# A change to a kernel

A Trainium2 kernel in Tile. Each change is traced through the code before it is run; then its result is given, and at the end why.

## The inputs

From the reference program:

~~~python
kernel_name = 'mk_conv_seq_d4_conv_nhwc64_106bd7'
~~~

The reference program's inputs, by name, type and shape:

~~~text
x: float32 [4, 64, 64, 64]
L0_conv_Wq: float32 [64, 64]
L0_conv_bq: float32 [64]
L0_conv_Wk: float32 [64, 64]
L0_conv_bk: float32 [64]
L0_conv_Wv: float32 [64, 64]
L0_conv_bv: float32 [64]
L0_conv_gamma: float32 [1]
L1_conv_ln1_g: float32 [64]
L1_conv_ln1_b: float32 [64]
L1_conv_pw1_w: float32 [64, 256]
L1_conv_pw1_b: float32 [256]
L1_conv_dw_w: float32 [3, 3, 1, 256]
L1_conv_dw_b: float32 [256]
L1_conv_sca_w: float32 [128, 128]
L1_conv_sca_b: float32 [128]
L1_conv_pw2_w: float32 [128, 64]
L1_conv_pw2_b: float32 [64]
L1_conv_beta: float32 [1, 1, 1, 64]
L1_conv_ln2_g: float32 [64]
L1_conv_ln2_b: float32 [64]
L1_conv_pw3_w: float32 [64, 256]
L1_conv_pw3_b: float32 [256]
L1_conv_pw4_w: float32 [128, 64]
L1_conv_pw4_b: float32 [64]
L1_conv_gamma: float32 [1, 1, 1, 64]
L3_conv_g_W: float32 [64, 32]
L3_conv_g_b: float32 [32]
L3_conv_phi_W: float32 [64, 32]
L3_conv_phi_b: float32 [32]
L3_conv_theta_W: float32 [64, 32]
L3_conv_theta_b: float32 [32]
L3_conv_w_W: float32 [32, 64]
L3_conv_w_b: float32 [64]
L3_conv_gamma: float32 [64]
L3_conv_beta: float32 [64]
~~~

## The kernel

This version passes the check below. Parts that the changes do not touch are left out, as marked.

~~~python
from contextlib import ExitStack
import concourse.bass as bass
import concourse.tile as tile
from concourse import mybir
from concourse.masks import make_identity
from concourse._compat import with_exitstack
F32 = mybir.dt.float32
AF = mybir.ActivationFunctionType
ALU = mybir.AluOpType
AX = mybir.AxisListType
PSUM = bass.MemoryType.PSUM
@with_exitstack
def general_path(ctx: ExitStack, tc: tile.TileContext, a: dict, out: bass.AP):
    nc = tc.nc
    B, H, W, C = a["x"].shape
    N = H * W
    assert (B, H, W, C) == (4, 64, 64, 64)
    EPS1, EPS3 = 1e-6, 1e-3
    const = ctx.enter_context(tc.tile_pool(name="const", bufs=1))
    keep = ctx.enter_context(tc.tile_pool(name="keep", bufs=1))
    big = ctx.enter_context(tc.tile_pool(name="big", bufs=3))
    xp = ctx.enter_context(tc.tile_pool(name="xp", bufs=3))
    wk = ctx.enter_context(tc.tile_pool(name="wk", bufs=8))
    vp = ctx.enter_context(tc.tile_pool(name="vp", bufs=1))
    sm = ctx.enter_context(tc.tile_pool(name="sm", bufs=3))
    pp = ctx.enter_context(tc.tile_pool(name="pp", bufs=2, space=PSUM))
    pa = ctx.enter_context(tc.tile_pool(name="pa", bufs=2, space=PSUM))
    def new_ps():
        return pp.tile([128, 1024], F32, tag="ps", name="ps")
    def new_acc():
        return pa.tile([128, 1024], F32, tag="acc", name="acc")
    def new_wk():
        return wk.tile([128, 1024], F32, tag="wk", name="wk")
    def new_big():
        return big.tile([128, 66 * 66], F32, tag="big", name="big")
    def new_x():
        return xp.tile([128, 32 * 65], F32, tag="x", name="x")[:, 0:2048]
    def new_xp():
        t = xp.tile([128, 32 * 65], F32, tag="x", name="x")
        return t.rearrange("p (w h) -> p w h", h=65)
# ... lines 41 to 43 left out
    xr = keep.tile([128, 2, N], F32, name="xr")
    wy = keep.tile([128, 2, W, C], F32, name="wy")
# ... lines 46 to 50 left out
    ident = const.tile([128, 128], F32, name="ident")
    make_identity(nc, ident)
    jmat = const.tile([128, 128], F32, name="jmat")
# ... lines 54 to 56 left out
    cmat = const.tile([128, 128], F32, name="cmat")
    nc.vector.tensor_sub(cmat, ident, jmat)
    bnmat = const.tile([128, 128], F32, name="bnmat")
    nc.gpsimd.memset(bnmat, 1.0 / (B * N))
    ones = const.tile([128, 64], F32, name="ones")
    nc.gpsimd.memset(ones, 1.0)
    eps1 = const.tile([128, 1], F32, name="eps1")
    nc.gpsimd.memset(eps1, EPS1)
    eps3 = const.tile([128, 1], F32, name="eps3")
# ... lines 66 to 83 left out
    rows = const.tile([n_rows, 128], F32, name="rows")
# ... lines 85 to 97 left out
    vec = const.tile([128, n_rows], F32, name="vec")
    ps = new_ps()
# ... lines 100 to 104 left out
    def V(nm, i=0, lo=0, hi=128):
        k = col[nm] + i
        return vec[lo:hi, k : k + 1]
    gam0 = const.tile([128, 1], F32, name="gam0")
# ... lines 109 to 111 left out
    def bcast_rows(nm):
        n = a[nm].shape[0]
        t = const.tile([128, n], F32, name="bc_" + nm)
        nc.gpsimd.dma_start(
            out=t, in_=a[nm].rearrange("(o n) -> o n", o=1).to_broadcast([128, n])
        )
        return t
# ... lines 119 to 123 left out
    def load2(nm):
        n = a[nm].shape[1]
        t = const.tile([128, n], F32, name="w_" + nm)
        for d in range(2):
            nc.gpsimd.dma_start(out=t[64 * d : 64 * d + 64, :], in_=a[nm])
        return t
# ... lines 130 to 133 left out
    def doubled(nm):
        n = a[nm].shape[1]
        t = const.tile([128, 2, 64], F32, name="d_" + nm)
        if n < 64:
            nc.gpsimd.memset(t, 0.0)
        for d in range(2):
            for e in range(2):
                nc.gpsimd.dma_start(out=t[64 * d : 64 * d + 64, e, 0:n], in_=a[nm])
        return t.rearrange("p e n -> p (e n)")
# ... lines 143 to 146 left out
    sca = const.tile([128, 128], F32, name="sca")
    nc.gpsimd.dma_start(out=sca, in_=a["L1_conv_sca_w"])
    pw2 = const.tile([128, C], F32, name="pw2")
    nc.gpsimd.dma_start(out=pw2, in_=a["L1_conv_pw2_w"])
    pw4 = const.tile([128, C], F32, name="pw4")
    nc.gpsimd.dma_start(out=pw4, in_=a["L1_conv_pw4_w"])
    www = const.tile([128, 65], F32, name="www")
# ... lines 154 to 157 left out
    diag = const.tile([128, 9, 128], F32, name="diag")
    for k in range(9):
        nc.vector.tensor_scalar_mul(diag[:, k, :], ident, V("L1_conv_dw_w", 2 * k))
    pwb = const.tile([128, 2, 2], F32, name="pwb")
# ... lines 162 to 164 left out
        ps = new_ps()
# ... lines 166 to 168 left out
    resb = const.tile([128, 2], F32, name="resb")
    nc.vector.tensor_mul(resb[:, 0:1], V("L1_conv_pw2_b"), V("L1_conv_beta"))
    nc.vector.tensor_mul(resb[:, 1:2], V("L1_conv_pw4_b"), V("L1_conv_gamma"))
    def load_x(bp):
        xs = [new_x(), new_x()]
        for g in range(4):
            ps = new_ps()
            for i in range(8):
                nc.tensor.transpose(
                    ps[:, bass.ts(i, 128)], xr[:, bp, bass.ts(8 * g + i, 128)], ident
                )
            v = ps.rearrange("p (i b h) -> p i b h", i=8, b=2)
            for i, copy in enumerate((nc.vector.tensor_copy, nc.scalar.copy)):
                dst = xs[i][:, bass.ts(g, 512)].rearrange("p (i h) -> p i h", h=H)
                copy(dst, v[:, :, i, :])
        return xs
    def tok(x, s, j):
        if len(x.shape) == 3:
            return x[64 * s : 64 * s + 64, bass.ts(j, 8), 0:64]
        return x[64 * s : 64 * s + 64, bass.ts(j, 512)]
    def layer0(x):
# ... lines 190 to 198 left out
        v = vp.tile([128, 32, C], F32, tag="v", name="v")
# ... lines 200 to 214 left out
        acc = [new_acc(), new_acc()]
        before = None
        for t in range(33):
            now = None
            if t < 32:
                e = [new_wk() for _ in range(4)]
                nmx = sm.tile([128, 4], F32, tag="nmx", name="nmx")
                sums = sm.tile([128, 4], F32, tag="sums", name="sums")
                vq = sm.tile([128, 4, C], F32, tag="vq", name="vq")
# ... lines 224 to 248 left out
            if now:
                nm = sm.tile([128, 1], F32, tag="nm", name="nm")
                nc.vector.tensor_reduce(nm, nmx, AX.X, ALU.min)
                wr = sm.tile([128, 4], F32, tag="wr", name="wr")
                act(wr, nmx, AF.Exp, bias=nm, scale=-1.0)
                tot = sm.tile([128, 1], F32, tag="tot", name="tot")
                prod = sm.tile([128, 4], F32, tag="prod", name="prod")
                stt(prod, sums, 1.0, wr, ALU.mult, ALU.mult, accum_out=tot)
                rec = sm.tile([128, 1], F32, tag="rec", name="rec")
# ... lines 258 to 268 left out
    def norm(x, g):
        y = new_xp()
        for j in range(4):
            ps = new_ps()
            xs = x[:, bass.ts(j, 512)]
            mm(ps[:, 0:512], cmat, xs, start=True, stop=True)
            t = new_wk()
            act(t[:, 0:512], ps[:, 0:512], AF.Square)
            mm(ps[:, 512:1024], jmat, t[:, 0:512], start=True, stop=True)
            act(t[:, 512:1024], ps[:, 512:1024], AF.Sqrt, bias=eps1)
            nc.vector.reciprocal(t[:, 0:512], t[:, 512:1024])
            stt(
                y[:, bass.ts(j, 8), 0:64],
                ps[:, 0:512].rearrange("p (w h) -> p w h", h=H),
                g,
                t[:, 0:512].rearrange("p (w h) -> p w h", h=H),
                ALU.mult,
                ALU.mult,
            )
        return y
    def layer1(x):
# ... lines 290 to 316 left out
        ysum = sm.tile([128, 4], F32, tag="ysum", name="ysum")
        for j in range(4):
# ... lines 319 to 338 left out
            stt(
# ... lines 340 to 342 left out
                y2,
                ALU.add,
                ALU.mult,
                accum_out=ysum[:, j : j + 1],
            )
        ytot = sm.tile([128, 1], F32, tag="ytot", name="ytot")
        nc.vector.tensor_reduce(ytot, ysum, AX.X, ALU.add)
        ps = new_ps()
        mm(ps[:, 0:1], sca, ytot, start=True, stop=True)
        ch = sm.tile([128, 1], F32, tag="ch", name="ch")
        nc.vector.tensor_scalar(ch, ps[:, 0:1], 1.0 / N, V("L1_conv_sca_b"), ALU.mult, ALU.add)
        pw2s = sm.tile([128, C], F32, tag="pw2s", name="pw2s")
        nc.vector.tensor_scalar_mul(pw2s, pw2, ch)
        for j in range(4):
# ... lines 357 to 366 left out
            t = new_wk()
            act(t[:, 0:512], ps[:, 0:512], AF.Identity, bias=resb[:, 0:1], scale=V("L1_conv_beta"))
            xs = x[:, bass.ts(j, 512)]
            nc.vector.tensor_add(xs, xs, t[:, 0:512])
        z = norm(x, V("L1_conv_ln2_g"))
        for j in range(4):
            t = new_wk()
            u = new_wk()
            for s in range(2):
# ... lines 376 to 385 left out
                act(t[:, cols], ps[:, 0:512], AF.Identity, bias=pwb[:, 1, 0:1])
                stt(u[:, cols], ps[:, 512:1024], pwb[:, 1, 1:2], t[:, cols], ALU.add, ALU.mult)
            ps = new_ps()
            for s in range(2):
                mm(ps[64 * s : 64 * s + 64, 0:512], pw4, u[:, bass.ts(s, 512)], start=True, stop=True)
            act(t[:, 0:512], ps[:, 0:512], AF.Identity, bias=resb[:, 1:2], scale=V("L1_conv_gamma"))
            nc.vector.tensor_add(
                z[:, bass.ts(j, 8), 0:64],
# ... lines 394 to 397 left out
    def neg_max(nmr, lhs, rhs, chunks):
        mx = sm.tile([128, 8, 4], F32, tag="mx", name="mx")
# ... lines 400 to 405 left out
        nm = sm.tile([128, 8], F32, tag="nm8", name="nm8")
        nc.vector.tensor_reduce(nm, mx, AX.X, ALU.max, negate=True)
        ps = new_ps()
        nc.tensor.transpose(ps[0:8, 0:128], nm, ident)
        nc.vector.tensor_copy(nmr, ps[0:8, 0:128])
    def layer2(x, b):
        bp, p0 = b // 2, 64 * (b % 2)
        nc.gpsimd.memset(x[:, :, 64:65], 1.0)
        ko, qm = new_big(), new_big()
        nc.gpsimd.memset(ko[64:65, 0:N], 1.0)
        for g in range(4):
            ps = new_ps()
            for i in range(8):
                nc.tensor.transpose(ps[0:64, bass.ts(i, 128)], x[:, 8 * g + i, 0:64], ident)
            nc.vector.tensor_copy(ko[0:64, bass.ts(g, 1024)], ps[0:64, :])
            nc.scalar.copy(qm[0:64, bass.ts(g, 1024)], ps[0:64, :])
        def maxima(ib):
            nmr = sm.tile([8, 128], F32, tag="nmr", name="nmr")
            neg_max(
                nmr,
                lambda r, ic: ko[0:64, bass.ts(ic, 128)],
                lambda r, jc: ko[0:64, bass.ts(jc, 512)],
                range(8 * ib, 8 * ib + 8),
            )
            nc.sync.dma_start(
                out=qm[64:65, bass.ts(ib, 1024)].rearrange("o (t n) -> o t n", t=8), in_=nmr
            )
        maxima(0)
        for ib in range(4):
            if ib < 3:
                maxima(ib + 1)
            acc = new_acc()
            before = None
            for jc in range(33):
                now = None
                if jc < 32:
                    ps = new_ps()
# ... lines 443 to 453 left out
                if before:
                    jb, eb = before
                    for r in range(2):
                        mm(
                            acc[0:65, bass.ts(r, 512)],
                            x[:, jb, :],
                            eb[:, bass.ts(r, 512)],
# ... lines 461 to 464 left out
            o = new_wk()
            nc.vector.tensor_copy(o[0:65, :], acc[0:65, :])
            ps = new_ps()
            for r in range(2):
# ... lines 469 to 480 left out
    def layer3(b):
        bp, p0 = b // 2, 64 * (b % 2)
        x = new_x()
        for g in range(2):
            ps = new_ps()
            for i in range(16):
                nc.tensor.transpose(
                    ps[:, bass.ts(i, 64)],
                    xr[p0 : p0 + 64, bp, bass.ts(16 * g + i, 128)],
                    ident[p0 : p0 + 64, p0 : p0 + 64],
                )
            nc.vector.tensor_copy(x[:, 1024 * g : 1024 * g + 512], ps[:, 0:512])
            nc.scalar.copy(x[:, 1024 * g + 512 : 1024 * g + 1024], ps[:, 512:1024])
        th, ph = new_big(), new_big()
        for s in range(2):
            for j in range(4):
# ... lines 497 to 500 left out
                nc.vector.tensor_scalar_add(th[:, cols], ps[:, 0:512], V("L3_conv_theta_b"))
                act(ph[:, cols], ps[:, 512:1024], AF.Identity, bias=V("L3_conv_phi_b"))
        gx = vp.tile([128, 32, 33], F32, tag="gx", name="gx")
        nc.gpsimd.memset(gx[:, :, 32:33], 1.0)
# ... lines 505 to 519 left out
        def maxima(nb):
            nmr = sm.tile([8, 128], F32, tag="nmr", name="nmr")
            neg_max(
                nmr,
                lambda r, ic: th[64 * r : 64 * r + 32, bass.ts(ic, 128)],
                lambda r, jc: ph[64 * r : 64 * r + 32, bass.ts(jc, 512)],
                range(8 * nb, 8 * nb + 8),
            )
# ... lines 528 to 534 left out
        for nb in range(4):
            if nb < 3:
                maxima(nb + 1)
            acc = new_acc()
            before = None
            for mc in range(33):
                now = None
                if mc < 32:
                    ps = new_ps()
                    for r in range(2):
                        rows_ = slice(64 * r, 64 * r + 33)
                        mm(
                            ps[:, bass.ts(r, 512)],
                            ph[rows_, bass.ts(mc, 128)],
                            th[rows_, bass.ts(2 * nb + r, 512)],
                            start=True,
# ... lines 551 to 555 left out
                if before:
                    mb, eb = before
                    for r in range(2):
                        mm(
                            acc[64 * r : 64 * r + 33, bass.ts(r, 512)],
                            gx[:, mb, :],
                            eb[:, bass.ts(r, 512)],
# ... lines 563 to 567 left out
            for r in range(2):
                rows_ = slice(64 * r, 64 * r + 33)
                nc.vector.tensor_copy(y[rows_, 0:512], acc[rows_, bass.ts(r, 512)])
            for r in range(2):
                rows_ = slice(64 * r, 64 * r + 33)
# ... lines 573 to 576 left out
                rec = sm.tile([128, 8], F32, tag="rec8", name="rec8")[p0 : p0 + 64, :]
# ... lines 578 to 583 left out
                )
    xs = None
    for b in range(B):
        if b % 2 == 0:
# ... lines 588 to 592 left out
    def channel_mean(src):
        ps = new_ps()
        for bp in range(2):
            part = sm.tile([128, C], F32, tag="part", name="part")
            nc.vector.tensor_reduce(part, src(bp).rearrange("p w c -> p c w"), AX.X, ALU.add)
            mm(ps[:, 0:C], bnmat, part, start=bp == 0, stop=bp == 1)
        return ps[:, 0:C]
    mean = const.tile([128, C], F32, name="mean")
    nc.vector.tensor_copy(mean, channel_mean(lambda bp: wy[:, bp]))
    def squares(bp):
        nc.vector.tensor_sub(wy[:, bp], wy[:, bp], mean.unsqueeze(1).to_broadcast([128, W, C]))
        t = new_big()[:, 0:N].rearrange("p (w c) -> p w c", c=C)
        act(t, wy[:, bp], AF.Square)
        return t
    scale = const.tile([128, C], F32, name="scale")
    act(scale, channel_mean(squares), AF.Sqrt, bias=eps3)
    nc.vector.reciprocal(scale, scale)
    nc.vector.tensor_mul(scale, scale, gam3)
    for bp in range(2):
        dst = out[2 * bp : 2 * bp + 2].rearrange("b h w c -> (b h) (w c)")
        for g in range(4):
# ... lines 614 to 616 left out
            nc.gpsimd.tensor_add(xv, xv, bet3.unsqueeze(1).to_broadcast([128, 16, C]))
            nc.vector.tensor_mul(wvv, wvv, scale.unsqueeze(1).to_broadcast([128, 16, C]))
            nc.vector.tensor_add(xv, xv, wvv)
            nc.sync.dma_start(out=dst[:, cols], in_=xr[:, bp, cols])
SHIFT0, SHIFT2 = -38.0, -80.0
LO, HI = 1e-26, 1e26
@with_exitstack
def fast_path(ctx: ExitStack, tc: tile.TileContext, a: dict, out: bass.AP, bad):
    nc = tc.nc
    B, H, W, C = a["x"].shape
    N = H * W
    assert (B, H, W, C) == (4, 64, 64, 64)
    EPS1, EPS3 = 1e-6, 1e-3
    const = ctx.enter_context(tc.tile_pool(name="const", bufs=1))
    keep = ctx.enter_context(tc.tile_pool(name="keep", bufs=1))
    big = ctx.enter_context(tc.tile_pool(name="big", bufs=5))
    ep = ctx.enter_context(tc.tile_pool(name="ep", bufs=6))
    tp = ctx.enter_context(tc.tile_pool(name="tp", bufs=2))
    xn = ctx.enter_context(tc.tile_pool(name="xn", bufs=1))
    sm = ctx.enter_context(tc.tile_pool(name="sm", bufs=2))
    pp = ctx.enter_context(tc.tile_pool(name="pp", bufs=3, space=PSUM))
    pa = ctx.enter_context(tc.tile_pool(name="pa", bufs=2, space=PSUM))
    PW = 65
    def new_ps(name="ps"):
        return pp.tile([128, 1024], F32, tag="ps", name=name)
    def new_acc(name="acc"):
        return pa.tile([128, 512], F32, tag="acc", name=name)
    def new_e(name="e"):
        return ep.tile([128, 2048], F32, tag="e", name=name)
    def new_t(name="t"):
        return tp.tile([128, 1024], F32, tag="t", name=name)
    def new_big(name):
        return big.tile([128, 4096], F32, tag="big", name=name)
    def new_pad(name="pad"):
        return big.tile([128, 66 * PW + 2], F32, tag="pad", name=name, bufs=1)
    mm = nc.tensor.matmul
    act = nc.scalar.activation
    stt = nc.vector.scalar_tensor_tensor
    X = keep.tile([128, B, 2048], F32, name="X")
    by_rows = "h (q p w) c -> p h q (w c)"
    rows_x = []
    for b in range(B):
        if b % 2 == 0:
            both = new_big("xr")
        t = both[:, bass.ts(b % 2, 2048)].rearrange("p (q n) -> p q n", n=128)
        src = a["x"][b].rearrange(by_rows, p=2, w=2)
        for g in range(2):
            for p in range(2):
                nc.sync.dma_start(
                    out=t[64 * p : 64 * p + 64, bass.ts(g, 8)], in_=src[p, :, bass.ts(g, 8)]
                )
        rows_x.append(t)
    ident = const.tile([128, 128], F32, name="ident")
    make_identity(nc, ident)
    cmat = const.tile([128, 128], F32, name="cmat")
    nc.gpsimd.memset(cmat, 0.0)
    sel = new_t("sel")[:, 0:128]
    nc.gpsimd.memset(sel, 0.0)
    for s in range(2):
        nc.gpsimd.memset(cmat[64 * s : 64 * s + 64, 64 * s : 64 * s + 64], -1.0 / C)
        nc.gpsimd.memset(sel[64 * s : 64 * s + 64, s:128:32], 1.0)
    nc.vector.tensor_add(cmat, cmat, ident)
    jsel = const.tile([128, 32], F32, name="jsel")
    nc.vector.tensor_scalar_mul(jsel, sel[:, 0:32], 1.0 / C)
    bsel = const.tile([128, 128], F32, name="bsel")
    ps = new_ps()
    nc.tensor.transpose(ps[:, 0:128], sel, ident)
    nc.vector.tensor_copy(bsel, ps[:, 0:128])
    eps1 = const.tile([128, 1], F32, name="eps1")
    nc.gpsimd.memset(eps1, EPS1)
    eps3 = const.tile([128, 1], F32, name="eps3")
    nc.gpsimd.memset(eps3, EPS3)
    ones = const.tile([128, 64], F32, name="ones")
    nc.gpsimd.memset(ones, 1.0)
    def blocks(nm, weight, n_out, places, width):
        t = const.tile([128, width], F32, name=nm)
        nc.gpsimd.memset(t, 0.0)
        for s, o in places:
            nc.gpsimd.dma_start(out=t[64 * s : 64 * s + 64, o : o + n_out], in_=a[weight])
        return t
# ... lines 697 to 708 left out
    for nm in names64 + names32 + names128:
        v = a[nm]
        if len(v.shape) == 4:
            v = v.rearrange("x y z c -> (x y z c)")
        flat[nm] = v
        col[nm] = n_rows
        n_rows += v.shape[0] // 128 if nm in names128 else 1
    rows = new_t("rows")[0:n_rows, 0:128]
    for nm in names128:
        r = flat[nm].shape[0] // 128
# ... lines 719 to 727 left out
    vec = const.tile([128, n_rows], F32, name="vec")
    ps = new_ps()
    nc.tensor.transpose(ps[:, :n_rows], rows, ident[:n_rows, :n_rows])
    nc.vector.tensor_copy(vec, ps[:, :n_rows])
    def V(nm, i=0, lo=0, hi=128):
        k = col[nm] + i
        return vec[lo:hi, k : k + 1]
    gam0 = const.tile([128, 1], F32, name="gam0")
# ... lines 736 to 738 left out
    def bcast_rows(nm):
        n = a[nm].shape[0]
        t = const.tile([128, n], F32, name="bc_" + nm)
        nc.gpsimd.dma_start(
            out=t, in_=a[nm].rearrange("(o n) -> o n", o=1).to_broadcast([128, n])
        )
        return t
# ... lines 746 to 748 left out
    sca = const.tile([128, 128], F32, name="sca")
    nc.gpsimd.dma_start(out=sca, in_=a["L1_conv_sca_w"])
    pw2 = const.tile([128, C], F32, name="pw2")
    nc.gpsimd.dma_start(out=pw2, in_=a["L1_conv_pw2_w"])
    pw3 = blocks("pw3", "L1_conv_pw3_w", 256, [(0, 0), (1, 0)], 256)
    pw4 = const.tile([128, C], F32, name="pw4")
# ... lines 755 to 762 left out
    for jj in range(2):
        t = const.tile([128, 128], F32, name=f"wo{jj}")
        nc.gpsimd.memset(t, 0.0)
        for s in range(2):
            p = 64 * s + 32 * jj
            nc.gpsimd.dma_start(out=t[p : p + 32, 64 * s : 64 * s + 64], in_=a["L3_conv_w_W"])
        wo.append(t)
    pwb = const.tile([128, 2, 2], F32, name="pwb")
    for i, (w_, sh, bi) in enumerate(
        ((pw1, "L1_conv_ln1_b", "L1_conv_pw1_b"), (pw3, "L1_conv_ln2_b", "L1_conv_pw3_b"))
    ):
        ps = new_ps()
# ... lines 775 to 777 left out
    resb = const.tile([128, 2], F32, name="resb")
    nc.vector.tensor_mul(resb[:, 0:1], V("L1_conv_pw2_b"), V("L1_conv_beta"))
    nc.vector.tensor_mul(resb[:, 1:2], V("L1_conv_pw4_b"), V("L1_conv_gamma"))
    sums0 = const.tile([128, B, 32], F32, name="sums0")
    sums2 = const.tile([128, B, 32], F32, name="sums2")
    ext3 = const.tile([128, B, 2, 2], F32, name="ext3")
    bst = const.tile([128, B, 2, 2, 6], F32, name="bst")
    def load_x(b):
        for g in range(2):
            ps = new_ps()
            for i in range(8):
                nc.tensor.transpose(ps[:, bass.ts(i, 128)], rows_x[b][:, 8 * g + i, :], ident)
            (nc.vector.tensor_copy if g else nc.scalar.copy)(X[:, b, bass.ts(g, 1024)], ps)
            yield 3.0
    def tok(x, s, j):
        return x[64 * s : 64 * s + 64, bass.ts(j, 512)]
    items, due = [], {}
    def at(i, fn):
        due.setdefault(i, []).append(fn)
    class Lane:
        def __init__(self):
            self.now, self.next, self.gens = 0.0, 0.0, []
        def add(self, *gens):
            if not self.gens:
                self.next = self.now
            self.gens += gens
        def step(self):
            try:
                self.next = max(self.next, self.now - 8.0) + next(self.gens[0])
            except StopIteration:
                self.gens.pop(0)
        def tick(self, us):
            self.now += us
            while self.gens and self.next <= self.now:
                self.step()
        def drain(self):
            while self.gens:
                self.step()
    conv, misc = Lane(), Lane()
    class Image:
        pass
    im = [Image() for _ in range(B)]
    def project0(b):
        x, m = X[:, b], im[b]
        m.q, kv = new_big("q"), new_big("kv")
        m.k = kv[:, 0:2048]
        m.v = kv[:, 2048:4096].rearrange("p (t c) -> p t c", c=C)
        for j in range(4):
            ps = new_ps()
            for s in range(2):
                mm(
                    ps[:, bass.ts(s, 512)], wq[64 * s : 64 * s + 64, :], tok(x, s, j),
                    start=True, stop=True,
                )
            nc.vector.tensor_scalar_add(
                m.q[:, 0:N].rearrange("p (s n) -> p s n", s=2)[:, :, bass.ts(j, 512)],
                ps.rearrange("p (s n) -> p s n", s=2),
                V("L0_conv_bq"),
            )
            yield 3.0
        for j in range(2):
            ps = new_ps()
            for i in range(2):
                mm(ps[:, bass.ts(i, 512)], wk, x[:, bass.ts(2 * j + i, 512)], start=True, stop=True)
            act(m.k[:, bass.ts(j, 1024)], ps, AF.Identity, bias=V("L0_conv_bk"))
            yield 3.0
        for j in range(2):
            ps = new_ps()
            for i in range(8):
                mm(ps[:, bass.ts(i, 128)], x[:, bass.ts(8 * j + i, 128)], wv, start=True, stop=True)
            for s in range(2):
                nc.vector.tensor_add(
                    m.v[:, 16 * s + 8 * j : 16 * s + 8 * j + 8, :],
                    ps.rearrange("p (t s c) -> p t s c", s=2, c=C)[:, :, s, :],
                    bv.unsqueeze(1).to_broadcast([128, 8, C]),
                )
            yield 3.0
    def layer0(b):
        x, m, first = X[:, b], im[b], len(items)
        tiles = {}
        def scores(t):
            es = [new_e() for _ in range(2)]
            zs = sm.tile([128, 4], F32, tag="zs", name="zs")
            vq = sm.tile([128, C], F32, tag="vq", name="vq", bufs=4)
            for g in range(4):
                ps = new_ps()
                for r in range(2):
                    rows_ = slice(64 * r, 64 * r + 64)
                    mm(
                        ps[:, bass.ts(r, 512)], m.q[rows_, bass.ts(t, 128)],
                        m.k[rows_, bass.ts(g, 512)], start=True, stop=True,
                    )
                act(
                    es[g // 2][:, bass.ts(g % 2, 1024)], ps, AF.Exp, bias=SHIFT0,
                    accum_out=zs[:, g : g + 1],
                )
            tot = sums0[:, b, t : t + 1]
            nc.vector.tensor_reduce(tot, zs, AX.X, ALU.add)
            rec = sm.tile([128, 1], F32, tag="rec", name="rec")
            nc.vector.reciprocal(rec, tot)
            nc.vector.tensor_scalar_mul(vq, m.v[:, t, :], rec)
            tiles[t] = es, vq
        def products(p, half):
            accs = [new_acc() for _ in range(2)]
            for t in (2 * p, 2 * p + 1):
                es, vq = tiles[t]
                for g in range(2):
                    for r in range(2):
                        mm(
                            accs[g][64 * r : 64 * r + 64, :], vq,
                            es[half][:, 1024 * g + 512 * r : 1024 * g + 512 * r + 512],
                            start=t == 2 * p, stop=t == 2 * p + 1,
                        )
            for g in range(2):
                xs = x[:, bass.ts(2 * half + g, 512)]
                stt(xs, accs[g], gam0, xs, ALU.mult, ALU.add)
        for t in range(32):
            items.append((lambda t=t: scores(t), 3.6))
        for p in range(16):
            for half in range(2):
                at(first + 2 * p + 2 + half, lambda p=p, half=half: products(p, half))
    def norm(x, g, y):
        var = None
        for jp in range(2):
            ps = new_ps()
            for i in range(2):
                mm(ps[:, bass.ts(i, 512)], cmat, x[:, bass.ts(2 * jp + i, 512)], start=True, stop=True)
            t = new_t()
            act(t, ps, AF.Square)
            nc.vector.tensor_copy(y[:, bass.ts(jp, 1024)], ps)
            yield 7.0
            if var is None:
                var = new_ps("var")
            for i in range(2):
                p = 32 * (2 * jp + i)
                mm(var[p : p + 32, 0:512], jsel, t[:, bass.ts(i, 512)], start=True, stop=True)
        t = new_t()
        act(t[:, 0:512], var[:, 0:512], AF.Sqrt, bias=eps1)
        nc.vector.reciprocal(t[:, 512:1024], t[:, 0:512])
        yield 10.0
        for jp in range(2):
            ps = new_ps()
            for i in range(2):
                p = 32 * (2 * jp + i)
                mm(
                    ps[:, bass.ts(i, 512)], bsel[p : p + 32, :], t[p : p + 32, 512:1024],
                    start=True, stop=True,
                )
            ys = y[:, bass.ts(jp, 1024)]
            stt(ys, ps, g, ys, ALU.mult, ALU.mult)
            yield 3.5
    def layer1(b):
        x = X[:, b]
        y = xn.tile([128, 2048], F32, tag="xn", name="xn")
        yield from norm(x, V("L1_conv_ln1_g"), y)
        yg = new_big("yg")[:, 0:N].rearrange("p (w h) -> p w h", h=H)
        ysum = sm.tile([128, 4], F32, tag="ysum", name="ysum")
        for r in (1, 0):
# ... lines 936 to 942 left out
            for j in range(4):
# ... lines 944 to 949 left out
                for s in range(2):
# ... lines 951 to 953 left out
                        AF.Identity, bias=pwb[:, 0, r : r + 1],
                    )
                yield 3.5
            for j in range(4):
                w0 = 16 * j
                y2 = yg[:, w0 : w0 + 16, :]
                out_ = y2 if r else new_t("y1").rearrange("p (w h) -> p w h", h=H)
                for k in range(9):
                    o = (w0 + k % 3) * PW + k // 3
                    win = pad[:, o : o + 16 * PW].rearrange("p (w h) -> p w h", h=PW)[:, :, 0:H]
                    wt = V("L1_conv_dw_w", 2 * k + r)
                    if k == 0:
                        nc.vector.tensor_scalar(out_, win, wt, V("L1_conv_dw_b", r), ALU.mult, ALU.add)
                    else:
                        stt(out_, win, wt, out_, ALU.mult, ALU.add)
                    yield 1.7
                if not r:
                    stt(y2, out_, 1.0, y2, ALU.mult, ALU.mult, accum_out=ysum[:, j : j + 1])
                    yield 1.7
        ytot = sm.tile([128, 1], F32, tag="ytot", name="ytot")
        nc.vector.tensor_reduce(ytot, ysum, AX.X, ALU.add)
        yield 3.5
        ps = new_ps()
        mm(ps[:, 0:1], sca, ytot, start=True, stop=True)
        ch = sm.tile([128, 1], F32, tag="ch", name="ch")
        nc.vector.tensor_scalar(ch, ps[:, 0:1], 1.0 / N, V("L1_conv_sca_b"), ALU.mult, ALU.add)
        pw2s = sm.tile([128, C], F32, tag="pw2s", name="pw2s")
        nc.vector.tensor_scalar_mul(pw2s, pw2, ch)
        yield 3.5
        for j in range(4):
            ps = new_ps()
            for s in range(2):
                w0 = 16 * j + s
                mm(
                    ps[64 * s : 64 * s + 64, 0:512], pw2s, yg[:, w0 : w0 + 15 : 2, :],
                    start=True, stop=True,
                )
            t = new_t()
            act(t[:, 0:512], ps[:, 0:512], AF.Identity, bias=resb[:, 0:1], scale=V("L1_conv_beta"))
            xs = x[:, bass.ts(j, 512)]
            nc.vector.tensor_add(xs, xs, t[:, 0:512])
            yield 3.5
        z = xn.tile([128, 2048], F32, tag="xn", name="xn")
        yield from norm(x, V("L1_conv_ln2_g"), z)
        for j in range(4):
            t, u = new_t(), new_t("u")
            for s in range(2):
                ps = new_ps()
# ... lines 1002 to 1007 left out
                act(t[:, cols], ps[:, 0:512], AF.Identity, bias=pwb[:, 1, 0:1])
                stt(u[:, cols], ps[:, 512:1024], pwb[:, 1, 1:2], t[:, cols], ALU.add, ALU.mult)
                yield 3.5
            ps = new_ps()
            for s in range(2):
                mm(ps[64 * s : 64 * s + 64, 0:512], pw4, u[:, bass.ts(s, 512)], start=True, stop=True)
            act(t[:, 0:512], ps[:, 0:512], AF.Identity, bias=resb[:, 1:2], scale=V("L1_conv_gamma"))
            xs = x[:, bass.ts(j, 512)]
            nc.vector.tensor_add(xs, xs, t[:, 0:512])
            yield 3.5
    def features2(b):
        x = X[:, b]
        im[b].ko = ko = new_big("ko")
        kv = ko[:, 0:N].rearrange("p (a e n) -> p a e n", e=2, n=128)
        for g in range(2):
            ps = new_ps()
            for i in range(8):
                nc.tensor.transpose(ps[:, bass.ts(i, 128)], x[:, bass.ts(8 * g + i, 128)], ident)
            for e in range(2):
                src = ps[64 * e : 64 * e + 64, :].rearrange("p (a n) -> p a n", n=128)
                for d, copy in enumerate((nc.vector.tensor_copy, nc.scalar.copy)):
                    copy(kv[64 * d : 64 * d + 64, bass.ts(g, 8), e, :], src)
            yield 7.0
    def layer2(b):
        x, m, first = X[:, b], im[b], len(items)
        xw = x.rearrange("p (w h) -> p w h", h=H)
        m.ph = None
        m.zs = sm.tile([128, 32, 4], F32, tag="zs2", name="zs2")
        es, acc = {}, {}
        def scores(n):
            ib = n // 8
            for jb in range(4 * (n % 8), 4 * (n % 8) + 4):
                ps = new_ps()
                for r in range(2):
                    rows_ = slice(64 * r, 64 * r + 64)
                    mm(
                        ps[:, bass.ts(r, 512)], m.ko[rows_, bass.ts(jb, 128)],
                        m.ko[rows_, bass.ts(2 * ib + r, 512)], start=True, stop=True,
                    )
                if jb % 2 == 0:
                    e = new_e()
                es[n, jb] = e[:, bass.ts(jb % 2, 1024)]
                act(es[n, jb], ps, AF.Exp, bias=SHIFT2, accum_out=m.zs[:, jb, ib : ib + 1])
        def products(n):
            ib = n // 8
            if n % 8 == 0:
                acc[0] = new_acc()
            for jb in range(4 * (n % 8), 4 * (n % 8) + 4):
                for r in range(2):
                    mm(
                        acc[0][64 * r : 64 * r + 64, :], xw[:, jb, :], es[n, jb][:, bass.ts(r, 512)],
                        start=jb == 0, stop=jb == 31,
                    )
            if n % 8 == 7:
                acc[1] = new_t("o")
                nc.vector.tensor_copy(acc[1][:, 0:512], acc[0])
        def turn(ib):
            if m.ph is None:
                m.ph = new_big("ph")
            ps = new_ps()
            for i in range(4):
                nc.tensor.transpose(ps[:, bass.ts(i, 128)], acc[1][:, bass.ts(i, 128)], ident)
            nc.vector.tensor_copy(
                m.ph[:, bass.ts(ib, 512)].rearrange("p (r q h) -> p q r h", r=2, q=4),
                ps[:, 0:512].rearrange("p (q r h) -> p q r h", q=4, r=2),
            )
        for n in range(32):
            items.append((lambda n=n: scores(n), 3.6))
            at(first + n + 1, lambda n=n: products(n))
            if n % 8 == 7:
                at(first + n + 2, lambda n=n: turn(n // 8))
    def close2(b):
        x, m = X[:, b], im[b]
        nc.vector.tensor_reduce(sums2[:, b, :], m.zs, AX.X, ALU.add)
        rz = sm.tile([128, 32], F32, tag="rz2", name="rz2")
        nc.vector.reciprocal(rz, sums2[:, b, :])
        for i in range(4):
            d = m.ph[:, bass.ts(i, 512)].rearrange("p (w h) -> p w h", h=H)
            nc.vector.tensor_mul(d, d, rz[:, bass.ts(i, 8)].unsqueeze(2).to_broadcast([128, 8, H]))
            xs = x[:, bass.ts(i, 512)]
            nc.vector.tensor_add(xs, xs, m.ph[:, bass.ts(i, 512)])
            yield 2.0
    wys = {}
    def open3(b):
        x, m = X[:, b], im[b]
        m.tg = new_big("tg")
        m.th = m.tg[:, 0:1024]
        m.gx = m.tg[:, 1024:2048].rearrange("p (t d) -> p t d", d=32)
        ps = new_ps()
        for nb in range(2):
            for jj in range(2):
                mm(
                    ps[:, bass.ts(nb, 512)], thw[jj], x[:, bass.ts(2 * nb + jj, 512)],
                    start=jj == 0, stop=jj == 1,
                )
        nc.vector.tensor_scalar_add(m.th, ps, V("L3_conv_theta_b"))
        yield 3.5
        for j in range(4):
            ps = new_ps()
            for s in range(2):
                mm(
                    ps[:, bass.ts(s, 512)], phw[64 * s : 64 * s + 64, :], tok(x, s, j),
                    start=True, stop=True,
                )
            nc.vector.tensor_scalar_add(
                m.ph[:, 0:N].rearrange("p (s n) -> p s n", s=2)[:, :, bass.ts(j, 512)],
                ps.rearrange("p (s n) -> p s n", s=2), V("L3_conv_phi_b"),
            )
            yield 3.5
        ps = new_ps()
        for t in range(16):
            mm(ps[:, bass.ts(t, 64)], x[:, bass.ts(t, 128)], gw, start=True, stop=True)
        for s in range(2):
            nc.vector.tensor_add(
                m.gx[:, bass.ts(s, 16), :],
                ps.rearrange("p (t s d) -> p t s d", s=2, d=32)[:, :, s, :],
                gb.unsqueeze(1).to_broadcast([128, 16, 32]),
            )
        yield 3.5
    def layer3(b):
        m, first = im[b], len(items)
        es, st = {}, {}
        def scores(n):
            nb, mc = n // 32, n % 32
            e = es[n] = new_e()
            tiles = [new_ps(), new_ps()]
            for k in range(4):
                rows_ = slice(32 * k, 32 * k + 32)
                mm(
                    tiles[k // 2][:, bass.ts(k % 2, 512)], m.ph[rows_, bass.ts(mc, 128)],
                    m.th[rows_, bass.ts(nb, 512)], start=True, stop=True,
                )
            for kp in range(2):
                act(e[:, bass.ts(kp, 1024)], tiles[kp], AF.Exp)
        def products(n):
            nb, mc = n // 32, n % 32
            e, esum = es[n], m.tg[:, 2048:4096]
            if mc == 0:
                st["y"] = new_acc()
            for k in range(4):
                mm(
                    st["y"][32 * k : 32 * k + 32, :], m.gx[:, mc, :], e[:, bass.ts(k, 512)],
                    start=mc == 0, stop=mc == 31,
                )
            if mc % 10 == 9:
                if mc == 9:
                    st["z"] = new_acc("accz")
                for k in range(4):
                    mm(
                        st["z"][32 * k : 32 * k + 32, :], ones[:, 0:32], e[:, bass.ts(k, 512)],
                        start=mc == 9, stop=False,
                    )
            elif mc == 1:
                nc.vector.tensor_add(esum, es[n - 1], e)
            elif mc:
                nc.vector.tensor_add(esum, esum, e)
            if mc == 31:
                st["yz"] = new_t("yz")
                nc.scalar.copy(st["yz"][:, 0:512], st["y"])
        def totals():
            z, yz = st["z"], st["yz"]
            for k in range(4):
                mm(
                    z[32 * k : 32 * k + 32, :], ones[:, 0:32], m.tg[:, 2048 + 512 * k : 2560 + 512 * k],
                    start=False, stop=True,
                )
            nc.vector.reciprocal(yz[:, 512:1024], z)
            nc.vector.tensor_mul(yz[:, 0:512], yz[:, 0:512], yz[:, 512:1024])
        def close(nb):
            yz = st["yz"]
            if b % 2 == 0 and nb == 0:
                wys["pair"] = new_big("wy") if b else new_pad("wy")
            if nb == 0:
                wys[b] = wys["pair"][:, bass.ts(b % 2, 2048)]
            ps = new_ps()
            for jj in range(2):
                mm(ps[:, bass.ts(jj, 512)], wo[jj], yz[:, 0:512], start=True, stop=True)
            wy = wys[b][:, bass.ts(nb, 1024)]
            act(wy, ps, AF.Identity, bias=V("L3_conv_w_b"))
            for i in range(2):
                nc.vector.bn_stats(bst[:, b, nb, i, :], wy[:, bass.ts(i, 512)])
            for i, op in enumerate((ALU.max, ALU.min)):
                nc.vector.tensor_reduce(ext3[:, b, nb, i : i + 1], yz[:, 512:1024], AX.X, op)
        for n in range(64):
            items.append((lambda n=n: scores(n), 1.0))
            at(first + n + 2, lambda n=n: products(n))
            if n % 32 == 31:
                at(first + n + 3, totals)
                at(first + n + 6, lambda n=n: close(n // 32))
    conv_from, misc_from, misc_to = {}, {}, {}
    for b in range(B):
        if b:
            misc_to[len(items)] = True
        layer0(b)
        if b + 1 < B:
            gens = [load_x(i) for i in range(1, B)] if b == 0 else []
            misc_from[32 * b + 2 if b == 0 else 32 * b + 16] = gens + [project0(b + 1)]
        conv_from[32 * b + 34] = layer1(b)
    misc_from[112] = [features2(0)]
    for b in range(B):
        misc_to[len(items)] = True
        f = len(items)
        layer2(b)
        more = [features2(b + 1)] if b + 1 < B else []
        if b == 0:
            misc_from[f + 16] = more
        else:
            misc_from[f + 3] = [close2(b - 1), open3(b - 1)] + more
            misc_to[len(items)] = True
            layer3(b - 1)
    f = len(items)
    misc_from[f - 56] = [close2(B - 1), open3(B - 1)]
    misc_to[f] = True
    layer3(B - 1)
    for gen in (load_x(0), project0(0)):
        for _ in gen:
            pass
    for i in range(max(max(due) + 1, len(items))):
        if i in misc_to:
            misc.drain()
        if i in misc_from:
            misc.add(*misc_from[i])
        if i in conv_from:
            conv.add(conv_from[i])
        us = 1.0
        if i < len(items):
            fn, us = items[i]
            fn()
        for lane in (conv, misc):
            lane.tick(us)
        for fn in due.get(i, []):
            fn()
        for lane in (conv, misc):
            lane.tick(us)
    half = new_t("half")[:, 0:128]
    for i in range(2):
        nc.vector.tensor_scalar_mul(half[:, 64 * i : 64 * i + 64], ident[:, 0:64], 0.5)
    for i in range(2):
        cols = slice(64 * i, 64 * i + 64)
        stt(half[:, cols], ident[:, 64:128], 0.5, half[:, cols], ALU.mult, ALU.add)
    mv = sm.tile([128, 2], F32, tag="mv", name="mv")
    nc.vector.bn_aggr(mv, bst.rearrange("p b n i s -> p (b n i s)"))
    ps = new_ps()
    mm(ps[:, 0:1], half, mv[:, 0:1], start=True, stop=True)
    mean = sm.tile([128, 1], F32, tag="mean", name="mean")
    nc.vector.tensor_copy(mean, ps[:, 0:1])
    dm = sm.tile([128, 1], F32, tag="dm", name="dm")
    nc.vector.tensor_sub(dm, mv[:, 0:1], mean)
    nc.vector.tensor_mul(dm, dm, dm)
    nc.vector.tensor_add(dm, dm, mv[:, 1:2])
    mm(ps[:, 512:513], half, dm, start=True, stop=True)
    scale = sm.tile([128, 1], F32, tag="scale", name="scale")
    act(scale, ps[:, 512:513], AF.Sqrt, bias=eps3)
    nc.vector.reciprocal(scale, scale)
    nc.vector.tensor_mul(scale, scale, V("L3_conv_gamma"))
    shift = sm.tile([128, 1], F32, tag="shift", name="shift")
    nc.vector.tensor_mul(shift, scale, mean)
    nc.vector.tensor_sub(shift, V("L3_conv_beta"), shift)
    for b in range(B):
        dst = out[b].rearrange(by_rows, p=2, w=2)
        for g in range(2):
            cols = bass.ts(g, 1024)
            xs, ws = X[:, b, cols], wys[b][:, cols]
            act(ws, ws, AF.Identity, bias=shift, scale=scale)
            nc.vector.tensor_add(xs, xs, ws)
            ps = new_ps()
            for i in range(8):
                nc.tensor.transpose(
                    ps[:, bass.ts(i, 128)], X[:, b, bass.ts(8 * g + i, 128)], ident
                )
            o = new_e("o")[:, 0:1024]
# ... lines 1279 to 1291 left out
    good = sm.tile([128, 3], F32, tag="good", name="good")
    total = 0
    for i, (v, lo, hi) in enumerate(vals):
        n = v.shape[1]
        total += 128 * n
        t = new_t("inside")
        nc.vector.tensor_scalar(t[:, 0:n], v, lo, None, ALU.is_ge)
        stt(t[:, 0:n], v, hi, t[:, 0:n], ALU.is_le, ALU.mult, accum_out=good[:, i : i + 1])
    ps = new_ps()
    mm(ps[0:1, 0:3], ones[:, 0:1], good, start=True, stop=True)
    cnt = sm.tile([1, 1], F32, tag="cnt", name="cnt")
    nc.vector.tensor_reduce(cnt, ps[0:1, 0:3], AX.X, ALU.add)
    nc.vector.tensor_scalar(bad, cnt, -1.0, float(total), ALU.mult, ALU.add)
@with_exitstack
def conv_seq_kernel(ctx: ExitStack, tc: tile.TileContext, a: dict, out: bass.AP):
    nc = tc.nc
    flag = ctx.enter_context(tc.tile_pool(name="flag", bufs=1))
    bad = flag.tile([1, 1], mybir.dt.int32, name="bad")
    fast_path(tc, a, out, bad)
    n_bad = nc.values_load(bad[0:1, 0:1], min_val=0, max_val=1 << 20)
    with tc.If(n_bad > 0):
        general_path(tc, a, out)
_INS = [
# ... lines 1315 to 1321 left out
_OUTS = [((4, 64, 64, 64), "float32")]
def kernel(**inputs):
    import numpy as _np
    import concourse.bacc as _bacc
    import concourse.tile as _tile
    from concourse import mybir as _mybir
    from concourse.bass_utils import run_bass_kernel_spmd as _run
    nc = _bacc.Bacc("TRN2", target_bir_lowering=False, num_devices=1)
    arrays, args = {}, {}
    for name in _INS:
        v = _np.ascontiguousarray(inputs[name])
        arrays[f"in_{name}_dram"] = v
        args[name] = nc.dram_tensor(
            f"in_{name}_dram", v.shape, _mybir.dt.from_np(v.dtype), kind="ExternalInput"
        ).ap()
    outs = [
        nc.dram_tensor(f"out_{i}_dram", shape, _mybir.dt.from_np(_np.dtype(dtype)), kind="ExternalOutput").ap()
        for i, (shape, dtype) in enumerate(_OUTS)
    ]
    with _tile.TileContext(nc) as tc:
        conv_seq_kernel(tc, args, outs[0])
    r = _run(nc, [arrays], core_ids=[0])
    return r.results[0]["out_0_dram"]
~~~

## The check

Each version is built for the chip and then run in the instruction-level simulator with its race detector on. The run must end, and the outputs must be finite and agree with the reference within bounds. A version can fail by a data race, a semaphore race, a deadlock, NaN or inf, wrong values, a read of memory that it has not written, or a refusal by the build. The simulator fills memory that was never written with NaN and refuses most reads of bytes that still belong to an earlier tile. Tile gives a tile its slot at its first write; tiles of one tag take their slots in the order in which the code first writes them, while other ready work may be reordered; a deadlock over slots is found when the kernel is built. The race detector takes semaphore waits and drains, with what follows from them, as order. Queue order serves between TensorE's matmuls and transposes, except in the row-tile case below; on another engine it does not order a compute instruction's write after an earlier compute instruction's read, whatever the distance. It also counts as data races, when nothing orders them, two engines on one PSUM bank and 32-partition quadrant, reads included; two matmuls from different row tiles of one tiling mode into one bank and quadrant; and two Pool instructions in which different Q7 cores both read or both write the same 16 partitions, the cores being counted from each operand's start partition. A wait on an engine's compute instruction covers its earlier compute instructions. Most reads of SBUF or PSUM bytes last written under another tensor's name are refused, padding included.

## Change 1, to the kernel above

~~~diff
--- before.py
+++ after.py
@@ -629,7 +629,7 @@
     EPS1, EPS3 = 1e-6, 1e-3
     const = ctx.enter_context(tc.tile_pool(name="const", bufs=1))
     keep = ctx.enter_context(tc.tile_pool(name="keep", bufs=1))
-    big = ctx.enter_context(tc.tile_pool(name="big", bufs=5))
+    big = ctx.enter_context(tc.tile_pool(name="big", bufs=3))
     ep = ctx.enter_context(tc.tile_pool(name="ep", bufs=6))
     tp = ctx.enter_context(tc.tile_pool(name="tp", bufs=2))
     xn = ctx.enter_context(tc.tile_pool(name="xn", bufs=1))
@@ -857,7 +857,7 @@
         tiles = {}
         def scores(t):
             es = [new_e() for _ in range(2)]
-            zs = sm.tile([128, 4], F32, tag="zs", name="zs")
+            zs = sm.tile([128, 4], F32, tag="zs", name="zs", bufs=4)
             vq = sm.tile([128, C], F32, tag="vq", name="vq", bufs=4)
             for g in range(4):
                 ps = new_ps()
@@ -871,16 +871,18 @@
                     es[g // 2][:, bass.ts(g % 2, 1024)], ps, AF.Exp, bias=SHIFT0,
                     accum_out=zs[:, g : g + 1],
                 )
+            tiles[t] = es, vq, zs
+        def scale(t):
+            es, vq, zs = tiles[t]
             tot = sums0[:, b, t : t + 1]
             nc.vector.tensor_reduce(tot, zs, AX.X, ALU.add)
             rec = sm.tile([128, 1], F32, tag="rec", name="rec")
             nc.vector.reciprocal(rec, tot)
             nc.vector.tensor_scalar_mul(vq, m.v[:, t, :], rec)
-            tiles[t] = es, vq
         def products(p, half):
             accs = [new_acc() for _ in range(2)]
             for t in (2 * p, 2 * p + 1):
-                es, vq = tiles[t]
+                es, vq, _ = tiles[t]
                 for g in range(2):
                     for r in range(2):
                         mm(
@@ -896,6 +898,8 @@
         for p in range(16):
             for half in range(2):
                 at(first + 2 * p + 2 + half, lambda p=p, half=half: products(p, half))
+        for t in range(32):
+            at(first + t, lambda t=t: scale(t))
     def norm(x, g, y):
         var = None
         for jp in range(2):
@@ -1059,14 +1063,15 @@
                         start=jb == 0, stop=jb == 31,
                     )
             if n % 8 == 7:
-                acc[1] = new_t("o")
-                nc.vector.tensor_copy(acc[1][:, 0:512], acc[0])
+                if m.ph is None:
+                    m.ph = big.tile([128, 4096], F32, tag="phx", name="phx", bufs=2)
+                nc.vector.tensor_copy(m.ph[:, 2048:2560], acc[0])
         def turn(ib):
-            if m.ph is None:
-                m.ph = new_big("ph")
             ps = new_ps()
             for i in range(4):
-                nc.tensor.transpose(ps[:, bass.ts(i, 128)], acc[1][:, bass.ts(i, 128)], ident)
+                nc.tensor.transpose(
+                    ps[:, bass.ts(i, 128)], m.ph[:, 2048 + 128 * i : 2176 + 128 * i], ident
+                )
             nc.vector.tensor_copy(
                 m.ph[:, bass.ts(ib, 512)].rearrange("p (r q h) -> p q r h", r=2, q=4),
                 ps[:, 0:512].rearrange("p (q r h) -> p q r h", q=4, r=2),
@@ -1192,8 +1197,8 @@
             items.append((lambda n=n: scores(n), 1.0))
             at(first + n + 2, lambda n=n: products(n))
             if n % 32 == 31:
-                at(first + n + 3, totals)
-                at(first + n + 6, lambda n=n: close(n // 32))
+                at(first + n + 5, totals)
+                at(first + n + 8, lambda n=n: close(n // 32))
     conv_from, misc_from, misc_to = {}, {}, {}
     for b in range(B):
         if b:
@@ -1222,23 +1227,26 @@
     for gen in (load_x(0), project0(0)):
         for _ in gen:
             pass
-    for i in range(max(max(due) + 1, len(items))):
-        if i in misc_to:
-            misc.drain()
-        if i in misc_from:
-            misc.add(*misc_from[i])
-        if i in conv_from:
-            conv.add(conv_from[i])
-        us = 1.0
-        if i < len(items):
-            fn, us = items[i]
-            fn()
-        for lane in (conv, misc):
-            lane.tick(us)
-        for fn in due.get(i, []):
-            fn()
-        for lane in (conv, misc):
-            lane.tick(us)
+    def run():
+        for i in range(max(max(due) + 1, len(items))):
+            if i in misc_to:
+                misc.drain()
+            if i in misc_from:
+                misc.add(*misc_from[i])
+            if i in conv_from:
+                conv.add(conv_from[i])
+            us = 1.0
+            if i < len(items):
+                fn, us = items[i]
+                fn()
+            for lane in (conv, misc):
+                lane.tick(us)
+            for fn in due.get(i, []):
+                fn()
+            for lane in (conv, misc):
+                lane.tick(us)
+    with tc.manual_schedule(engines={mybir.EngineType.PE, mybir.EngineType.Activation, mybir.EngineType.DVE}):
+        run()
     half = new_t("half")[:, 0:128]
     for i in range(2):
         nc.vector.tensor_scalar_mul(half[:, 64 * i : 64 * i + 64], ident[:, 0:64], 0.5)
~~~

### Trace

1. The hunks, in order.
- `big` pool `bufs` goes from 5 to 3 (tag "big", 16 KiB per partition per slot).
- `zs` in `layer0` gets `bufs=4`.
- The reduce, reciprocal and `vq` scaling leave `scores(t)` for a new `scale(t)`. `tiles[t]` now also carries `zs`, and `products` unpacks three values.
- `scale(t)` is registered at `first + t`.
- In `layer2`, the staging tile "o" becomes columns 2048:2560 of `m.ph`, and `m.ph` becomes tag "phx", `bufs=2`.
- `turn` transposes out of those columns.
- In `layer3`, `totals` moves from `first + n + 3` to `first + n + 5`, and `close` from `n + 6` to `n + 8`.
- The main loop is wrapped in `run()` under `tc.manual_schedule` for PE, Activation and DVE.

2. Space. Tag "big" drops by 2 × 16384 bytes and "phx" adds 2 × 16384 bytes, so that part is level. The two extra `zs` slots are 16-byte rows, padded to 32 bytes each, which is 64 bytes more. Growth is small and no sum is needed.

3. `scale` and its order. `at(first + t, ...)` runs after `scores(t)` at the same index, because `fn()` precedes `due`. `products(p, 0)` sits at `first + 2p + 2` and needs `vq` of tiles 2p and 2p+1, which are scaled at `first + 2p` and `first + 2p + 1`. For p = 0 the scales are at 0 and 1 and the products at 2 and 3. For p = 15 the scales are at 30 and 31 and the products at 32 and 33. `zs` is fully written by the four `accum_out=zs[:, g : g + 1]` before `scale` reads it. The name `scale` is local to `layer0`, so the later `scale = sm.tile(...)` is untouched. This hunk holds.

4. Staging in `m.ph`. `products(n)` with n % 8 == 7 runs at `first + n + 1` and writes columns 2048:2560. `turn` runs at `first + n + 2` and reads exactly those, then writes `bass.ts(ib, 512)`, at most columns 1536:2048. The next staging write is eight indices later. `close2` reads 0:2048, all four blocks written. `open3` then rewrites 0:4096 in its four j trips. The copy is PSUM to SBUF on DVE, and the transposes go SBUF to PSUM on PE; both are legal. For "phx", ph(0) and ph(1) fill two slots, and ph(2) is first written in `layer2(2)`, issued after `layer3(0)`, the last reader of ph(0). No fault here.

5. Tag "big" with three slots, at the start. First writes in code order: `both = new_big("xr")` for b = 0 (images 0 and 1), again for b = 2 (images 2 and 3), then `m.q, kv = new_big("q"), new_big("kv")` of `project0(0)`. The DMAs fill both xr tiles, and the `tensor_scalar_add` takes the third slot for q. The first write of kv is `act(m.k[:, bass.ts(j, 1024)], ps, AF.Identity, ...)`, which needs a fourth slot. Can an xr tile be free by then?

6. The first xr tile is read by `load_x(0)` and `load_x(1)` through `rows_x[b]`. `load_x(0)` is issued before `project0(0)`. `load_x(1)` is in `gens = [load_x(i) for i in range(1, B)]`, added at `misc_from[2]`, so its transposes are issued after items 0 and 1. The second xr tile is read by `load_x(2)` and `load_x(3)`, later still. Neither xr tile can therefore be released until `load_x(1)` has run.

7. Could `load_x(1)` run ahead of the blocked write? Item 0, `scores(0)`, has matmuls with `m.k[rows_, bass.ts(g, 512)]` as moving operand, so it needs kv. Its `ps` tiles come before those of `load_x(1)` in tag "ps", and tiles of one tag are first written in code order. `load_x(1)`'s transposes write `ps` tiles, so they stand behind `scores(0)`. The manual schedule, if it keeps code order on PE, puts them behind it on PE as well. The cycle closes: kv waits for xr's release, the release waits for `load_x(1)`, `load_x(1)` waits for `scores(0)`, and `scores(0)` waits for kv. With five slots, xr, xr, q and kv fit together.

8. A second place in the same tag: suppose the xr tiles were gone. `project0(1)` is queued in the same misc lane and reaches kv(1) only a handful of items into `layer0(0)`, since each item ticks 7.2 µs in total and the steps cost 3.0 µs. q(0) and kv(0) are still read up to `scores(31)` and `scale(31)`. With q(1) that makes three live tiles, so kv(1) has no slot until work issued after it finishes. The tag is short by two here too, since yg of `layer1` would want a fifth.

9. `totals` against `esum`. For nb = 0 `totals` is at `first + 36`. `products(33)` is at `first + 35` with mc = 1, so `nc.vector.tensor_add(esum, es[n - 1], e)` has already restarted `esum` for nb = 1. `totals` then sums `m.tg[:, 2048 + 512 * k : 2560 + 512 * k]` holding only two tiles of the wrong half. At the old `first + 34` only `products(32)`, mc = 0, ran, and that does not touch `esum`. `st["z"]` still names the old accumulator, since it is reassigned by `products(41)` at `first + 43`; `close` at `first + 39` reads the old `yz`. The denominators of the first half would be finite and far from right. For nb = 1 no later restart follows in that image, as its `esum` is in its own `m.tg`.

10. Left-out lines in `layer1` and in constant setup cannot release xr early, because the `load_x` readers and the tile request are printed. What `manual_schedule` accepts is not shown; the slot cycle does not rest on it.

11. Weighing. The slot cycle of steps 5 to 7 is certain on every order that keeps a tag's first writes in code order, and it is met while the kernel is built. The wrong `esum` of step 9 would be met only in a completed run. The forecast is a deadlock over the slots of tag "big", at the first `kv` tile, with wrong values second.

Verdict before the run: it deadlocks (chance of passing: 2 in 100).

### Result

The version deadlocked.

~~~text
DeadlockException: Deadlock detected!
Tile pad_2259 (needed by I-2260, InstMemset from kernel.py::941) is waiting for a slot of tag 'pad' (without tag= or offset=, a tile's tag is its name) of pool 'big' (bufs=1); all of that tag's slots are held by pad_1813.
Tile kv_261 (needed by I-281, InstActivation from kernel.py::842) is waiting for a slot of tag 'big' of pool 'big' (bufs=3); all of that tag's slots are held by q_260, xr_87, xr_96.
Tile ps_297 (needed by I-298, InstMatmult from kernel.py::847) is waiting for a slot of tag 'ps' (without tag= or offset=, a tile's tag is its name) of pool 'pp' (bufs=3); all of that tag's slots are held by ps_278, ps_282, ps_286.
If the tiles on a line above must be live at the same time, raise bufs= for their tag or give some of them another tag.
  line 1349, in kernel: with _tile.TileContext(nc) as tc:
~~~

## Trying a fix

Steps 5 to 7 found it: `kv_261` needs a fourth slot beside `q_260`, `xr_87` and `xr_96`; `ps_297` and `pad_2259` queue behind. Step 8's shortage shares the cure: `kv` can borrow the idle "phx" slots. Step 9's early `esum` restart is mended too.

~~~diff
--- before.py
+++ after.py
@@ -820,5 +820,6 @@
     def project0(b):
         x, m = X[:, b], im[b]
-        m.q, kv = new_big("q"), new_big("kv")
+        m.q = new_big("q")
+        kv = big.tile([128, 4096], F32, tag="phx", name="kv", bufs=2)
         m.k = kv[:, 0:2048]
         m.v = kv[:, 2048:4096].rearrange("p (t c) -> p t c", c=C)
@@ -1198,5 +1199,5 @@
             at(first + n + 2, lambda n=n: products(n))
             if n % 32 == 31:
-                at(first + n + 5, totals)
+                at(first + n + 4, totals)
                 at(first + n + 8, lambda n=n: close(n // 32))
     conv_from, misc_from, misc_to = {}, {}, {}
@@ -1218,6 +1219,7 @@
             misc_from[f + 16] = more
         else:
-            misc_from[f + 3] = [close2(b - 1), open3(b - 1)] + more
+            misc_from[f + 3] = [close2(b - 1), open3(b - 1)]
             misc_to[len(items)] = True
+            misc_from[len(items) + 3] = more
             layer3(b - 1)
     f = len(items)
~~~

Tag "big" then holds at most two `q` and one `yg`, and "phx" two `kv`, dead before `ph`. Moving `features2(2)` to index 195 avoids a fourth live tile beside `yg`, `ko` and `tg` near index 167. `totals` at `first + 35` is registered before `products(33)`, so it reads a whole `esum`. Space is unchanged. The remaining risk is the left-out lines of `layer1` and the manual order. Chance of passing: 80 in 100.

The patched version passed the check.

The run confirms the slots and the combined patch, though not on a chip. The patch cures the fault and keeps the manual schedule. It gives up the overlap of `features2(2)` and `features2(3)` with `layer2`, and one index of delay for `totals`. None of the three hunks ran alone; index 167 rests partly on left-out lines of `layer1`. "at most two `q` and one `yg`" is false: `big` first holds both xr tiles and q(0), later `ko`, `tg` and the `wy` of images 2 and 3 too.

## Why change 1 failed

The deciding rules are stated with the check: a tile takes its slot at its first write, and tiles of one tag are first written in code order. A slot is released only after the tile's last access, here a read. Before the change these lines were protected by `bufs=5`, under which both xr tiles, q and kv fit together.

On a chip. The build stops while the instructions are being ordered, so no program exists and nothing reaches a chip.

The trace in hindsight. Steps 5 to 7 decided it: kv as fourth tile against three slots, with `load_x(1)` behind it. Step 7 routes the cycle through `scores(0)`; the message shows the jam sooner, at ps_297 within `project0(0)`.

Step 8's total holds, but the five meet later than it suggests: near index 48, when `project0(2)` asks for q(2) and kv(2) while q(1), kv(1) and yg of `layer1(0)` are live.

Step 9 recounts correctly: `totals` at `first + 36` follows `products(33)` at `first + 35`. It was not run. The patched version lacks this fault: at `first + n + 4`, index `first + 35`, `totals` is registered before `products(33)` and so runs first.

Step 7's order on PE was partly a guess about `manual_schedule`. The result settles the doubt about the slots.

To carry over. When a change lowers `bufs` of a shared tag, list that tag's tiles in order of first write and check, for each tile beyond the count, whether the last readers of the tiles that then hold the slots are issued after it and need something it blocks.
